# A change to a kernel

A Trainium2 kernel in Tile for eight cores. Each change is traced through the code before it is run; then its result is given, and at the end why.

## The inputs

From the reference program:

~~~python
kernel_name = 'mk_adj_preln_d2_adj_r2_860890'
~~~

The reference program's inputs, by name, type and shape, before any split over the cores:

~~~text
x: bfloat16 [2048, 256]
adj: bfloat16 [2048, 2048]
L0_gnn_W: bfloat16 [256, 256]
L0_gnn_attn_l: bfloat16 [256, 1]
L0_gnn_attn_r: bfloat16 [256, 1]
L1_gnn_W1: bfloat16 [256, 64]
L1_gnn_W2: bfloat16 [64, 64]
L1_gnn_W3: bfloat16 [256, 64]
L1_gnn_U1: bfloat16 [2, 256, 256]
L1_gnn_U2: bfloat16 [2, 256, 256]
L1_gnn_U3: bfloat16 [2, 256, 256]
L1_gnn_gamma: bfloat16 [256]
L1_gnn_beta: bfloat16 [256]
~~~

## The kernel

This version passes the check below. Lines that stand in the diff are not repeated here, as marked.

~~~python
import math
import numpy as np
import concourse.bass as bass
from concourse import mybir
from concourse.masks import make_identity
AF = mybir.ActivationFunctionType
OP = mybir.AluOpType
AX = mybir.AxisListType
# ... lines 9 to 16 stand in the diff
    return {"x": (eight, None), "adj": (eight, None)}
def kernel(tc, ins, outs):
    nc = tc.nc
    V, S, G, T = nc.vector, nc.scalar, nc.gpsimd, nc.tensor
    S.preload_act_table_set("natural_log_exp_and_others")
    with (
        tc.sbuf_pool(name="p", bufs=1) as p,
        tc.sbuf_pool(name="w2", bufs=2) as w2,
        tc.psum_pool(name="pb", bufs=3) as pb,
        tc.psum_pool(name="pa", bufs=2) as pa,
    ):
        def mk(shape, dt, name):
            return p.tile(shape, dt, name=name)
        def big(shape, dt=f32):
            return pb.tile(shape, dt, name="big")
        def sm(shape, dt=f32):
            return pa.tile(shape, dt, name="sm")
        as_, aall = mk([128, 4], f32, "as_"), mk([128, 8, 4], f32, "aall")
        hs, hall = mk([128, 2, W], bf, "hs"), mk([128, 8, 2, W], bf, "hall")
        xs, xall = mk([128, 2, W], bf, "xs"), mk([128, 8, 2, W], bf, "xall")
        xas, xaall = mk([128, 2, W], bf, "xas"), mk([128, 8, 2, W], bf, "xaall")
        ks = [mk([64, 256], bf, "ks%d" % s) for s in range(2)]
        kall = [mk([65, 8, 256], bf, "kall%d" % s) for s in range(2)]
        fbs, fball = mk([128, 2, 512], bf, "fbs"), mk([128, 8, 2, 512], bf, "fball")
        css, csall = mk([128, 16], f32, "css"), mk([128, 16], f32, "csall")
        os_, oall = mk([128, 2, 256], bf, "os_"), mk([128, 8, 2, 256], bf, "oall")
        shared = [t[:] for t in (aall, hall, xall, xaall, fball, csall)] + [k[0:64] for k in kall]
        with (
            tc.manual_schedule(engines={ET.PE, ET.DVE, ET.Activation}),
            tc.collective(replica_groups=[list(range(8))], shared_outs=shared, sems=8) as cc,
# ... lines 47 to 57 stand in the diff
            alr = mk([128, 2, 2], bf, "alr")
            W1, W3 = mk([128, 2, 64], bf, "W1"), mk([128, 2, 64], bf, "W3")
            Wm2 = mk([64, 64], bf, "Wm2")
            gam, bet = mk([128, 256], bf, "gam"), mk([128, 256], bf, "bet")
            U = [mk([128, 2, 2, 256], bf, "U%d" % k) for k in range(3)]
            ld = nc.sync.dma_start
            ld(out=x[:], in_=ins["x"].rearrange("(t p) d -> p t d", p=128))
            ld(out=Ws[:], in_=ins["L0_gnn_W"].rearrange("(b p) o -> p b o", p=128))
            for k, nm in enumerate(("L0_gnn_attn_l", "L0_gnn_attn_r")):
                ld(out=alr[:, :, k:k + 1], in_=ins[nm].rearrange("(b p) o -> p b o", p=128))
            for t in range(2):
                ld(out=adj[:, t, :], in_=ins["adj"][t * 128:(t + 1) * 128, :])
            ld(out=W1[:], in_=ins["L1_gnn_W1"].rearrange("(b p) o -> p b o", p=128))
            ld(out=Wm2[:], in_=ins["L1_gnn_W2"][:, :])
            ld(out=W3[:], in_=ins["L1_gnn_W3"].rearrange("(b p) o -> p b o", p=128))
            for k in range(3):
                ld(out=U[k][:], in_=ins["L1_gnn_U%d" % (k + 1)].rearrange("s (b p) o -> p s b o", p=128))
            ld(out=gam[:], in_=ins["L1_gnn_gamma"][:].partition_broadcast(128))
# ... lines 76 to 176 stand in the diff
            rj, F2 = mk([128, 16], f32, "rj"), mk([128, 16], f32, "F2")
# ... lines 178 to 189 stand in the diff
                t1 = w2.tile([128, 4, 256], bf, name="t1")
                for k in range(4):
# ... lines 192 to 243 stand in the diff
                    for b in range(2):
                        T.matmul(pk[:, k, 0:256], lhsT=w[:, b, :], rhs=xt[:, b, :], start=b == 0, stop=b == 1)
                    if k:
# ... lines 247 to 285 stand in the diff
                        j = 8 * c + k
                        T.matmul(ps[:, k, :], lhsT=kf[0:65, j * 128:(j + 1) * 128], rhs=q[0:65, t * 128:(t + 1) * 128], start=True, stop=True)
                    S.activation(eT[:, t, 8 * c:8 * c + 8, :], ps[:], AF.Exp)
                def total(t):
# ... lines 290 to 377 stand in the diff
            fbT = [mk([128, 4, 256], bf, "fbT%d" % s) for s in range(2)]
            cs = mk([128, 2], f32, "cs")
            st = {}
            def smoothing(s, src_all, own, width):
                def colsum():
                    V.tensor_reduce(cs[:], csall[:].rearrange("p (r f) -> p f r", r=8), AX.X, OP.add)
                if s == 0:
                    fill.append(colsum)
                for t in range(2):
                    def mm(j, t=t):
                        if j == 0:
                            st["ps"] = sm([128, width])
                        if j < 16:
                            T.matmul(st["ps"][:], lhsT=adjT[:, j, t * 128:(t + 1) * 128], rhs=src_all[:, j // 2, j % 2, 0:width], start=j == 0, stop=False)
                        else:
                            T.matmul(st["ps"][:], lhsT=idb[:], rhs=own[:, t, 0:width], start=False, stop=True)
                    for j in range(17):
                        fill.append(lambda j=j, mm=mm: mm(j))
                    def evac(t=t):
                        ps = st["ps"]
                        if s == 0:
                            V.tensor_scalar(rc[:, t, 0:1], ps[:, 256:257], 1e-12, None, OP.max)
                            V.tensor_scalar(rc[:, t, 1:2], cs[:, t:t + 1], 1.0, 1e-12, OP.add, OP.max)
                            V.reciprocal(rc[:, t, :], rc[:, t, :])
                    fill.append(evac)
                    for k in range(2):
                        def sc(t=t, k=k):
                            ps = st["ps"]
                            o = fbs if s == 0 else fb2
                            S.activation(o[:, t, k * 256:(k + 1) * 256], ps[:, k * 256:(k + 1) * 256] if s else ps[:, 0:256], AF.Copy, scale=rc[:, t, k:k + 1])
                        fill.append(sc)
                if s == 0:
                    fill.append(lambda: gather(fball[:], fbs[:]))
            def zpart(s, base):
                o = fbs if s == 0 else fb2
                for t in range(2):
                    def tr(t=t):
                        ps = sm([128, 4, 128], bf)
                        for b in range(4):
                            T.transpose(ps[:, b, :], o[:, t, b * 128:(b + 1) * 128], idb[:])
                        S.activation(fbT[s][:, :, t * 128:(t + 1) * 128], ps[:], AF.Copy)
                    fill.append(tr)
                    def zz(t=t):
                        ps = sm([128, 256])
                        for k in range(4):
# ... lines 423 to 475 stand in the diff
~~~

## The check

Each version is built for the chip and then run in the instruction-level simulator with its race detector on. The run must end, and the outputs must be finite and agree with the reference within bounds. A version can fail by a data race, a semaphore race, a deadlock, NaN or inf, wrong values, a read of memory that it has not written, or a refusal by the build. The simulator fills memory that was never written with NaN and refuses most reads of bytes that still belong to an earlier tile. Tile gives a tile its slot at its first write; tiles of one tag take their slots in the order in which the code first writes them, while other ready work may be reordered; a deadlock over slots is found when the kernel is built.

## Change 1, to the kernel above

~~~diff
--- before.py
+++ after.py
@@ -9,8 +9,8 @@
 ET = mybir.EngineType
 bf = mybir.dt.bfloat16
 f32 = mybir.dt.float32
-N_BIS = 9
-SPLIT = 9
+N_BIS = 8
+RANGE = math.log(20480.0)
 W = 258
 def input_shard_spec():
     eight = ("core_a", "core_b", "hbm")
@@ -47,11 +47,18 @@
         ):
             sems = list(cc.sems)
             def gather(dst, src):
+                waits.append(send(dst, src))
+                wait()
+            waits = []
+            def wait():
+                cc.wait_inc(*waits[0][:2], acquire=[waits[0][2]])
+                waits.pop(0)
+            def send(dst, src):
                 sem = sems.pop(0)
                 d = dst.rearrange("p r a b -> p r (a b)") if len(dst.shape) == 4 else dst
                 s = src.rearrange("p a b -> p (a b)") if len(src.shape) == 3 else src
                 n = cc.remote_dma_broadcast_einops(d, s, remote_sem=sem, repeat="R p f -> S p R f")
-                cc.wait_inc(sem, n, acquire=[dst])
+                return sem, n, dst
             x = mk([128, 2, 256], bf, "x")
             adj = mk([128, 2, 2048], bf, "adj")
             Ws = mk([128, 2, 256], bf, "Ws")
@@ -76,101 +83,109 @@
             ld(out=bet[:], in_=ins["L1_gnn_beta"][:].partition_broadcast(128))
             idf = mk([128, 128], f32, "idf")
             idb = mk([128, 128], bf, "idb")
+            idh = mk([128, N_BIS, 128], bf, "idh")
             make_identity(nc, idf[:])
-            V.tensor_copy(idb[:], idf[:])
             one = mk([128, 1], bf, "one")
-            V.memset(one[:], 1.0)
+            neg = mk([128, 1], bf, "neg")
+            sg = mk([128, 4], bf, "sg")
             eps = mk([128, 1], f32, "eps")
-            V.memset(eps[:], 1e-5)
-            for t in range(2):
-                V.memset(hs[:, t, 256:258], 1.0)
-                V.memset(xs[:, t, 256:258], 1.0)
-                V.memset(xas[:, t, 256:258], 1.0)
-            V.memset(as_[:, 3:4], 0.0)
-            for k in kall:
-                G.memset(k[64:65], 1.0)
-            cm = mk([128, N_BIS], f32, "cm")
-            cp = mk([128, N_BIS], f32, "cp")
-            for n in range(1, N_BIS):
-                G.memset(cm[:, n - 1:n], 2.0 ** -(n + 1))
-                G.memset(cp[:, n - 1:n], -(2.0 ** -(n + 1)))
-            G.memset(cm[:, N_BIS - 1:N_BIS], 2.0 ** -N_BIS)
-            G.memset(cp[:, N_BIS - 1:N_BIS], 0.0)
+            mid = mk([128, 1], f32, "mid")
+            G.memset(one[:], 1.0)
+            G.memset(neg[:], -1.0)
+            G.memset(sg[:], 0.0)
+            G.memset(eps[:], 1e-5)
+            G.memset(mid[:], -0.5 * RANGE)
+            for b in (hs, xs, xas):
+                G.memset(b[:, :, 256:258], 1.0)
+            G.memset(as_[:, 3:4], 0.0)
             fill = []
             def slot(k):
                 for _ in range(k):
                     if fill:
                         fill.pop(0)()
             def flush():
-                while fill:
-                    fill.pop(0)()
-            def ln_rstd(mv, nm):
-                rs = mk(list(mv.shape[:-1]), f32, nm + "rs")
-                S.activation(rs[:], mv[..., 1], AF.Ln, bias=eps[:])
-                S.activation(rs[:], rs[:], AF.Exp, scale=-0.5)
-                return rs
+                slot(len(fill))
             mv0 = mk([128, 2, 2], f32, "mv0")
             st0 = mk([128, 2, 6], f32, "st0")
             tmp0 = mk([128, 2, 256], f32, "tmp0")
             h0 = mk([128, 2, 256], bf, "h0")
-            for t in range(2):
-                V.bn_stats(st0[:, t, :], x[:, t, :])
-                V.bn_aggr(mv0[:, t, :], st0[:, t, :])
-            rs0 = ln_rstd(mv0, "l0")
+            rs0 = mk([128, 2], f32, "rs0")
             WT = mk([128, 2, 256], bf, "WT")
-            ps = sm([128, 2, 2, 128], bf)
+            Wa = mk([128, 2, 2], bf, "Wa")
+            h0T = mk([128, 2, 256], bf, "h0T")
+            V.bn_stats(st0[:, 0, :], x[:, 0, :])
+            V.bn_stats(st0[:, 1, :], x[:, 1, :])
+            V.bn_aggr(mv0[:, 0, :], st0[:, 0, :])
+            V.bn_aggr(mv0[:, 1, :], st0[:, 1, :])
+            V.tensor_copy(idb[:], idf[:])
+            S.activation(rs0[:], mv0[:, :, 1], AF.Ln, bias=eps[:])
+            S.activation(rs0[:], rs0[:], AF.Exp, scale=-0.5)
+            psw = sm([128, 2, 2, 128], bf)
             for t in range(2):
                 for b in range(2):
-                    T.transpose(ps[:, b, t, :], Ws[:, t, b * 128:(b + 1) * 128], idb[:])
+                    T.transpose(psw[:, b, t, :], Ws[:, t, b * 128:(b + 1) * 128], idb[:])
+            S.activation(WT[:], psw[:].rearrange("p b t i -> p b (t i)"), AF.Copy)
             for t in range(2):
                 V.tensor_scalar(tmp0[:, t, :], x[:, t, :], mv0[:, t, 0:1], 0.0, OP.subtract, OP.max)
-            S.activation(WT[:], ps[:].rearrange("p b t i -> p b (t i)"), AF.Copy)
-            V.tensor_scalar(h0[:, 0, :], tmp0[:, 0, :], rs0[:, 0:1], None, OP.mult)
-            V.tensor_scalar(h0[:, 1, :], tmp0[:, 1, :], rs0[:, 1:2], None, OP.mult)
-            Wa = mk([128, 2, 2], bf, "Wa")
             pw = sm([128, 2, 2])
             for b in range(2):
                 for o in range(2):
                     T.matmul(pw[:, b, :], lhsT=WT[:, o, b * 128:(b + 1) * 128], rhs=alr[:, o, :], start=o == 0, stop=o == 1)
             S.activation(Wa[:], pw[:], AF.Copy)
-            h0T = mk([128, 2, 256], bf, "h0T")
-            ps = sm([128, 2, 2, 128], bf)
-            for t in range(2):
+            ph0 = sm([128, 2, 2, 128], bf)
+            for t in range(2):
+                V.tensor_scalar(h0[:, t, :], tmp0[:, t, :], rs0[:, t:t + 1], None, OP.mult)
                 for b in range(2):
-                    T.transpose(ps[:, b, t, :], h0[:, t, b * 128:(b + 1) * 128], idb[:])
-            V.tensor_copy(h0T[:], ps[:].rearrange("p b t i -> p b (t i)"))
+                    T.transpose(ph0[:, b, t, :], h0[:, t, b * 128:(b + 1) * 128], idb[:])
+            V.tensor_copy(h0T[:], ph0[:].rearrange("p b t i -> p b (t i)"))
             pab = big([128, 2, 512])
             pa2 = sm([128, 2])
+            ph = big([128, 2, 512])
+            for b in range(2):
+                T.matmul(pab[:, 1, 0:256], lhsT=Wa[:, b, 1:2].to_broadcast([128, 128]), rhs=h0T[:, b, :], start=b == 0, stop=b == 1)
             for t in range(2):
                 for b in range(2):
                     T.matmul(pa2[:, t:t + 1], lhsT=h0T[:, b, t * 128:(t + 1) * 128], rhs=Wa[:, b, 1:2], start=b == 0, stop=b == 1)
-            for k in (1, 0):
-                for b in range(2):
-                    T.matmul(pab[:, k, 0:256], lhsT=Wa[:, b, k:k + 1].to_broadcast([128, 128]), rhs=h0T[:, b, :], start=b == 0, stop=b == 1)
-            a1b = mk([128, 256], f32, "a1b")
+            V.tensor_reduce(as_[:, 2:3], pab[:, 1, 0:256], AX.X, OP.max)
             V.tensor_copy(as_[:, 0:2], pa2[:])
-            V.tensor_reduce(as_[:, 2:3], pab[:, 1, 0:256], AX.X, OP.max)
-            gather(aall[:], as_[:])
-            S.activation(a1b[:], pab[:, 0, 0:256], AF.Copy)
-            ph = big([128, 2, 512])
+            waits.append(send(aall[:], as_[:]))
             for t in range(2):
                 for b in range(2):
                     T.matmul(ph[:, t, 0:256], lhsT=h0T[:, b, t * 128:(t + 1) * 128], rhs=Ws[:, b, :], start=b == 0, stop=b == 1)
-                if t:
-                    S.activation(hs[:, t, 0:256], ph[:, t, 0:256], AF.Copy)
+            V.tensor_copy(hs[:, 0, 0:256], ph[:, 0, 0:256])
+            S.activation(hs[:, 1, 0:256], ph[:, 1, 0:256], AF.Copy)
+            waits.append(send(hall[:], hs[:]))
+            wait()
+            wait()
+            for b in range(2):
+                T.matmul(pab[:, 0, 0:256], lhsT=Wa[:, b, 0:1].to_broadcast([128, 128]), rhs=h0T[:, b, :], start=b == 0, stop=b == 1)
+            a1b = mk([128, 256], f32, "a1b")
+            S.activation(a1b[:], pab[:, 0, 0:256], AF.Copy)
+            adjT = mk([128, 16, 256], bf, "adjT")
+            psT = [None, None]
+            def adjtr(g, t):
+                if t == 0:
+                    psT[g] = big([128, 8, 256], bf)
+                for k in range(8):
+                    j = 8 * g + k
+                    T.transpose(psT[g][:, k, t * 128:(t + 1) * 128], adj[:, t, j * 128:(j + 1) * 128], idb[:])
+            adjtr(0, 0)
+            adjtr(0, 1)
+            adjtr(1, 0)
+            adjtr(1, 1)
+            def adjev(q, eng):
+                src = psT[q // 2][:, 4 * (q % 2):4 * (q % 2) + 4, :]
+                if eng is V:
+                    V.tensor_copy(adjT[:, 4 * q:4 * q + 4, :], src)
                 else:
-                    V.tensor_copy(hs[:, t, 0:256], ph[:, t, 0:256])
-            gather(hall[:], hs[:])
-            adjT = mk([128, 16, 256], bf, "adjT")
-            for g in range(2):
-                ps = big([128, 8, 256], bf)
-                for k in range(8):
-                    for t in range(2):
-                        j = 8 * g + k
-                        T.transpose(ps[:, k, t * 128:(t + 1) * 128], adj[:, t, j * 128:(j + 1) * 128], idb[:])
-                V.tensor_copy(adjT[:, 8 * g:8 * g + 4, :], ps[:, 0:4, :])
-                S.activation(adjT[:, 8 * g + 4:8 * g + 8, :], ps[:, 4:8, :], AF.Copy)
+                    S.activation(adjT[:, 4 * q:4 * q + 4, :], src, AF.Copy)
+            adjev(0, V)
             xm1 = mk([128, 2, 256], f32, "xm1")
+            G.tensor_scalar(xm1[:], x[:], 1.0, None, OP.subtract)
+            for n in range(N_BIS):
+                G.tensor_scalar(idh[:, n, :], idf[:], 2.0 ** -(n + 2), None, OP.mult)
+            for k in kall:
+                G.memset(k[64:65], 1.0)
             a2x = mk([128, 1], f32, "a2x")
             bj = mk([128, 8, 2], f32, "bj")
             sp = mk([128, 256], f32, "sp")
@@ -178,12 +193,31 @@
             E2 = mk([128, 256], bf, "E2")
             V.tensor_reduce(a2x[:], aall[:, :, 2], AX.X, OP.max)
             V.tensor_scalar(sp[:], a1b[:], a2x[:], 0.0, OP.add, OP.max)
+            V.tensor_scalar(bj[:], aall[:, :, 0:2], a2x[:], None, OP.subtract)
             S.activation(E2[:], sp[:], AF.Exp, scale=-0.8)
-            V.tensor_scalar(bj[:], aall[:, :, 0:2], a2x[:], None, OP.subtract)
             bjf = bj[:].rearrange("p a b -> p (a b)")
             S.activation(rj[:], bjf, AF.Exp, scale=0.8)
             S.activation(F2[:], bjf, AF.Exp, scale=0.2)
-            V.tensor_scalar(xm1[:], x[:], 1.0, None, OP.subtract)
+            for q in range(1, 4):
+                adjev(q, S)
+            W1T = mk([64, 2, 128], bf, "W1T")
+            W12 = mk([128, 2, 64], bf, "W12")
+            psq = sm([64, 2, 128], bf)
+            for b in range(2):
+                T.transpose(psq[:, b, :], W1[:, b, :], idb[:])
+            S.activation(W1T[:], psq[:], AF.Copy)
+            pcs = big([128, 16])
+            for j in range(16):
+                for t in range(2):
+                    T.matmul(pcs[:, j:j + 1], lhsT=adj[:, t, j * 128:(j + 1) * 128], rhs=one[:], start=t == 0, stop=t == 1)
+            S.activation(css[:], pcs[:], AF.Copy)
+            pwq = big([128, 2, 64])
+            for b in range(2):
+                T.matmul(pwq[:, b, :], lhsT=W1T[:, b, :], rhs=Wm2[:], start=True, stop=True)
+            S.activation(W12[:], pwq[:], AF.Copy)
+            sem = sems.pop(0)
+            n = cc.remote_dma_broadcast_einops(csall[:], css[:], remote_sem=sem, rearrange="R p (S f) -> S p (R f)")
+            cc.wait_inc(sem, n, acquire=[csall[:]])
             po = [sm([128, 257]) for t in range(2)]
             t4 = mk([128, 16, 256], bf, "t4")
             for g in range(4):
@@ -192,52 +226,48 @@
                     j = 4 * g + k
                     V.tensor_scalar(t1[:, k, :], E2[:], rj[:, j:j + 1], F2[:, j:j + 1], OP.max, OP.mult)
                 V.tensor_tensor(t4[:, 4 * g:4 * g + 4, :], t1[:], adjT[:, 4 * g:4 * g + 4, :], OP.mult)
-            for t in range(2):
-                for j in range(16):
-                    T.matmul(po[t][:], lhsT=t4[:, j, t * 128:(t + 1) * 128], rhs=hall[:, j // 2, j % 2, 0:257], start=j == 0, stop=j == 15)
-            W1T = mk([64, 2, 128], bf, "W1T")
-            W12 = mk([128, 2, 64], bf, "W12")
-            ps = big([64, 2, 128], bf)
-            for b in range(2):
-                T.transpose(ps[:, b, :], W1[:, b, :], idb[:])
-            V.tensor_copy(W1T[:], ps[:])
-            pw = big([128, 2, 64])
-            for b in range(2):
-                T.matmul(pw[:, b, :], lhsT=W1T[:, b, :], rhs=Wm2[:], start=True, stop=True)
-            V.tensor_copy(W12[:], pw[:])
-            pcs = big([128, 16])
-            for j in range(16):
-                for t in range(2):
-                    T.matmul(pcs[:, j:j + 1], lhsT=adj[:, t, j * 128:(j + 1) * 128], rhs=one[:], start=t == 0, stop=t == 1)
+                for j in range(4 * g, 4 * g + 4):
+                    for t in range(2):
+                        T.matmul(po[t][:], lhsT=t4[:, j, t * 128:(t + 1) * 128], rhs=hall[:, j // 2, j % 2, 0:257], start=j == 0, stop=j == 15)
             x1 = mk([128, 2, 256], f32, "x1")
             rd = mk([128, 2], f32, "rd")
             mv1 = mk([128, 2, 2], f32, "mv1")
             st1 = mk([128, 2, 6], f32, "st1")
-            nmr = mk([128, 2], f32, "nmr")
             rs1 = mk([128, 2], f32, "rs1")
             xT = mk([128, 2, 256], bf, "xT")
+            ez = mk([128, 2, 256], f32, "ez")
+            rl = mk([128, 2, 256], f32, "rl")
             qT = [mk([65, 256], bf, "qT%d" % s) for s in range(2)]
-            for t in range(2):
+            TT = range(2)
+            for t in TT:
                 V.tensor_scalar(rd[:, t:t + 1], po[t][:, 256:257], 1e-9, None, OP.add)
-                V.reciprocal(rd[:, t:t + 1], rd[:, t:t + 1])
-                ez = w2.tile([128, 256], f32, name="ez")
-                rl = w2.tile([128, 256], f32, name="rl")
-                S.activation(ez[:], po[t][:, 0:256], AF.Exp, scale=rd[:, t:t + 1])
-                S.activation(rl[:], po[t][:, 0:256], AF.Relu, scale=rd[:, t:t + 1])
-                V.scalar_tensor_tensor(ez[:], ez[:], 1.0, xm1[:, t, :], OP.min, OP.add)
-                V.tensor_tensor(x1[:, t, :], ez[:], rl[:], OP.add)
+            V.reciprocal(rd[:], rd[:])
+            for t in TT:
+                S.activation(ez[:, t, :], po[t][:, 0:256], AF.Exp, scale=rd[:, t:t + 1])
+            V.scalar_tensor_tensor(rl[:, 1, :], po[1][:, 0:256], rd[:, 1:2], xm1[:, 1, :], OP.mult, OP.add)
+            S.activation(rl[:, 0, :], po[0][:, 0:256], AF.Relu, scale=rd[:, 0:1])
+            V.scalar_tensor_tensor(ez[:, 0, :], ez[:, 0, :], 1.0, xm1[:, 0, :], OP.min, OP.add)
+            V.tensor_tensor(rl[:, 1, :], rl[:, 1, :], xm1[:, 1, :], OP.max)
+            V.tensor_tensor(x1[:, 0, :], ez[:, 0, :], rl[:, 0, :], OP.add)
+            V.scalar_tensor_tensor(x1[:, 1, :], ez[:, 1, :], 1.0, rl[:, 1, :], OP.min, OP.add)
+            for t in TT:
                 V.bn_stats(st1[:, t, :], x1[:, t, :])
+            for t in TT:
                 V.bn_aggr(mv1[:, t, :], st1[:, t, :])
                 S.activation(rs1[:, t:t + 1], mv1[:, t, 1:2], AF.Ln, bias=eps[:])
                 S.activation(rs1[:, t:t + 1], rs1[:, t:t + 1], AF.Exp, scale=-0.5)
-            for t in range(2):
-                tmp = w2.tile([128, 256], f32, name="ez")
-                V.tensor_scalar(tmp[:], x1[:, t, :], mv1[:, t, 0:1], 0.0, OP.subtract, OP.max)
-                V.tensor_scalar(xs[:, t, 0:256], tmp[:], rs1[:, t:t + 1], None, OP.mult)
+            for t in TT:
+                V.tensor_scalar(ez[:, t, :], x1[:, t, :], mv1[:, t, 0:1], 0.0, OP.subtract, OP.max)
+            for t in TT:
+                V.tensor_scalar(xs[:, t, 0:256], ez[:, t, :], rs1[:, t:t + 1], None, OP.mult)
+            def xtr(src, dst, t):
                 ps = sm([128, 2, 128], bf)
                 for b in range(2):
-                    T.transpose(ps[:, b, :], xs[:, t, b * 128:(b + 1) * 128], idb[:])
-                S.activation(xT[:, :, t * 128:(t + 1) * 128], ps[:], AF.Copy)
+                    T.transpose(ps[:, b, :], src[:, t, b * 128:(b + 1) * 128], idb[:])
+                if t:
+                    V.tensor_copy(dst[:, :, t * 128:(t + 1) * 128], ps[:])
+                else:
+                    S.activation(dst[:, :, t * 128:(t + 1) * 128], ps[:], AF.Copy)
             def kq(s, xt):
                 pk = big([64, 2, 512])
                 for k, w in enumerate((W3, W12)):
@@ -247,39 +277,36 @@
                         S.activation(qT[s][0:64], pk[:, k, 0:256], AF.Copy)
                     else:
                         V.tensor_copy(ks[s][:], pk[:, k, 0:256])
+            for t in TT:
+                xtr(xs, xT, t)
             kq(0, xT)
-            gather(kall[0][0:64], ks[0][:])
-            gather(xall[:], xs[:])
+            waits.append(send(kall[0][0:64], ks[0][:]))
+            waits.append(send(xall[:], xs[:]))
+            wait()
+            wait()
             x1b = mk([128, 2, 256], f32, "x1b")
-            V.tensor_tensor(x1b[:], x1[:], bet[:, None, :].to_broadcast([128, 2, 256]), OP.add)
-            V.tensor_copy(css[:], pcs[:])
-            sem = sems.pop(0)
-            n = cc.remote_dma_broadcast_einops(csall[:], css[:], remote_sem=sem, rearrange="R p (S f) -> S p (R f)")
-            cc.wait_inc(sem, n, acquire=[csall[:]])
-            def attend(s, xx, dst):
+            G.tensor_tensor(x1b[:], x1[:], bet[:, None, :].to_broadcast([128, 2, 256]), OP.add)
+            eT = mk([128, 2, 16, 128], bf, "eT")
+            def attend(s, xx, finish):
                 nm = "a%d" % s
                 q = qT[s]
                 kf = kall[s][:].rearrange("p r i -> p (r i)")
-                m = mk([128, 2], f32, nm + "m")
                 nmx = mk([128, 2], bf, nm + "nmx")
                 mx = mk([128, 2, 2], f32, nm + "mx")
-                eT = mk([128, 2, 16, 128], bf, "eT")
-                c9 = mk([128, 2], f32, nm + "c9")
-                lr = mk([128, 2], f32, nm + "lr")
-                th = [mk([128, 1], f32, nm + "th%d" % t) for t in range(2)]
-                wm = mk([128, 2, N_BIS], f32, nm + "wm")
-                wd = mk([128, 2, N_BIS], f32, nm + "wd")
-                def rowmax(t, c):
+                nc9 = mk([128, 2], f32, nm + "nc9")
+                F = mk([128, 4], f32, nm + "F")
+                def row(t, c):
                     ps = big([128, 1024])
                     for h in range(2):
                         T.matmul(ps[:, h * 512:(h + 1) * 512], lhsT=q[0:64, t * 128:(t + 1) * 128], rhs=kf[0:64, c * 1024 + h * 512:c * 1024 + (h + 1) * 512], start=True, stop=True)
+                    return ps
+                def rowmax(t, c, ps):
                     V.tensor_reduce(mx[:, t, c:c + 1], ps[:], AX.X, OP.max)
-                def maxrow(t):
-                    V.tensor_tensor(m[:, t:t + 1], mx[:, t, 0:1], mx[:, t, 1:2], OP.max)
-                    V.tensor_scalar(nmx[:, t:t + 1], m[:, t:t + 1], -1.0, None, OP.mult)
+                def negmax(t):
+                    V.tensor_scalar(nmx[:, t:t + 1], mx[:, t, 0:1], mx[:, t, 1:2], -1.0, OP.max, OP.mult)
                     ps = sm([128, 128])
                     T.matmul(ps[:], lhsT=nmx[:, t:t + 1].to_broadcast([128, 128]), rhs=idb[:], start=True, stop=True)
-                    S.activation(q[64:65, t * 128:(t + 1) * 128], ps[64:65, :], AF.Copy)
+                    return ps
                 def expT(t, c):
                     ps = big([128, 8, 128])
                     for k in range(8):
@@ -290,88 +317,107 @@
                     ps = sm([128, 1])
                     for j in range(16):
                         T.matmul(ps[:], lhsT=eT[:, t, j, :], rhs=one[:], start=j == 0, stop=j == 15)
-                    S.activation(lr[:, t:t + 1], ps[:], AF.Ln, scale=0.1 / 2048)
-                    tb1 = w2.tile([128, 1], bf, name="tb1_%d" % t)
-                    S.activation(tb1[:], lr[:, t:t + 1], AF.Exp, scale=0.5)
-                    V.tensor_scalar(c9[:, t:t + 1], ps[:], 0.9, None, OP.mult)
-                    return tb1
-                def tables(t):
-                    S.activation(th[t][:], lr[:, t:t + 1], AF.Exp, scale=0.5)
-                    S.activation(wm[:, t, :], cm[:], AF.Exp, scale=lr[:, t:t + 1])
-                    S.activation(wd[:, t, :], cp[:], AF.Exp, scale=lr[:, t:t + 1])
-                    V.tensor_tensor(wd[:, t, :], wd[:, t, :], wm[:, t, :], OP.subtract)
-                dg = [None, None]
-                mask = [None, None]
-                tbs = [None, None]
-                def bcast(t, tb1):
-                    T.matmul(dg[t][:, 1, 0:128], lhsT=tb1[:].to_broadcast([128, 128]), rhs=idb[:], start=True, stop=True)
-                    tbs[t] = w2.tile([128, 128], bf, name="tb%d" % t)
-                    S.activation(tbs[t][:], dg[t][:, 1, 0:128], AF.Copy)
-                def half(t, h, final=False):
-                    j0, j1 = ((0, SPLIT), (SPLIT, 16))[h]
-                    if h == 0:
-                        mask[t] = w2.tile([128, 16, 128], bf, name="mask%d" % t)
-                    V.tensor_tensor(mask[t][:, j0:j1, :], eT[:, t, j0:j1, :], tbs[t][:, None, :].to_broadcast([128, j1 - j0, 128]), OP.is_ge)
-                    if not final:
-                        for j in range(j0, j1):
-                            T.matmul(dg[t][:, 0, 0:128], lhsT=eT[:, t, j, :], rhs=mask[t][:, j, :], start=j == 0, stop=j == 15)
-                def update(t, n):
-                    junk = w2.tile([128, 128], f32, name="junk")
-                    F = w2.tile([128, 1], f32, name="F%d" % t)
-                    v = w2.tile([128, 1], f32, name="v%d" % t)
-                    tb1 = w2.tile([128, 1], bf, name="tb1_%d" % t)
-                    V.tensor_tensor_reduce(junk[:], dg[t][:, 0, 0:128], idf[:], 1.0, 0.0, OP.mult, OP.add, F[:])
-                    V.tensor_scalar(v[:], F[:], c9[:, t:t + 1], wd[:, t, n - 1:n], OP.is_ge, OP.mult)
-                    V.scalar_tensor_tensor(tb1[:], v[:], wm[:, t, n - 1:n], th[t][:], OP.add, OP.mult)
+                    S.activation(nc9[:, t:t + 1], ps[:], AF.Copy, scale=-0.9)
+                ps00, ps01, ps10, ps11 = row(0, 0), row(0, 1), row(1, 0), row(1, 1)
+                rowmax(0, 0, ps00)
+                rowmax(0, 1, ps01)
+                pn = negmax(0)
+                S.activation(q[64:65, 0:128], pn[64:65, :], AF.Copy)
+                expT(0, 0)
+                rowmax(1, 0, ps10)
+                expT(0, 1)
+                rowmax(1, 1, ps11)
+                pn = negmax(1)
+                slot(FILL0)
+                mk1 = [w2.tile([128, 16, 128], bf, name="mf%d" % t) for t in TT]
+                def uni(t, c):
+                    V.tensor_scalar(mk1[t][:, 8 * c:8 * c + 8, :], eT[:, t, 8 * c:8 * c + 8, :], math.exp(-0.5 * RANGE), None, OP.is_ge)
+                dg = [None]
+                def sl(h):
+                    return slice(64 * h, 64 * h + 64)
+                def fmm(t, h, m, j0, j1):
+                    for j in range(j0, j1):
+                        T.matmul(dg[0][sl(h), t, 0:64], lhsT=eT[:, t, j, sl(h)], rhs=m[:, j, :], start=j == 0, stop=j == 15)
+                def uf(t, c):
+                    for h in TT:
+                        fmm(t, h, mk1[t][:, :, sl(h)], 8 * c, 8 * c + 8)
+                uni(0, 0)
+                V.tensor_copy(q[64:65, 128:256], pn[64:65, :])
+                uni(0, 1)
+                expT(1, 0)
+                expT(1, 1)
+                dg[0] = big([128, 2, 512])
+                for h in TT:
+                    fmm(0, h, mk1[0][:, :, sl(h)], 0, 16)
+                total(0)
+                kb = [big([128, 2, 512]) for t in TT]
+                tbs = [None] * 4
+                def upd(i, n):
+                    t, h = i // 2, i % 2
+                    junk = w2.tile([128, 64], f32, name="junk")
+                    V.tensor_tensor_reduce(junk[sl(h)], dg[0][sl(h), t, 0:64], idf[sl(h), sl(h)], 1.0, 0.0, OP.mult, OP.add, F[sl(h), i:i + 1])
+                    S.activation(sg[sl(h), i:i + 1], F[sl(h), i:i + 1], AF.Sign, bias=nc9[sl(h), t:t + 1])
+                    T.matmul(kb[t][:, h, 0:64], lhsT=sg[:, i:i + 1].to_broadcast([128, 128]), rhs=idh[:, n - 1, sl(h)], start=n == 1, stop=True)
                     if n < N_BIS:
-                        V.scalar_tensor_tensor(th[t][:], v[:], wm[:, t, n - 1:n], th[t][:], OP.add, OP.mult)
-                    bcast(t, tb1)
-                def apply(t):
-                    me = w2.tile([128, 16, 128], bf, name="me%d" % t)
-                    ps = sm([128, 257])
-                    for h in range(2):
-                        half(t, h, final=True)
-                        j0, j1 = ((0, SPLIT), (SPLIT, 16))[h]
-                        V.tensor_tensor(me[:, j0:j1, :], mask[t][:, j0:j1, :], eT[:, t, j0:j1, :], OP.mult)
-                        for j in range(j0, j1):
-                            T.matmul(ps[:], lhsT=me[:, j, :], rhs=xx[:, j // 2, j % 2, 0:257], start=j == 0, stop=j == 15)
-                    rr = w2.tile([128, 1], f32, name="rr%d" % t)
-                    V.reciprocal(rr[:], ps[:, 256:257])
-                    S.activation(dst[:, t, 0:256], ps[:, 0:256], AF.Copy, scale=rr[:])
-                rowmax(0, 0)
-                rowmax(0, 1)
-                rowmax(1, 0)
-                maxrow(0)
-                expT(0, 0)
-                rowmax(1, 1)
-                expT(0, 1)
-                maxrow(1)
-                expT(1, 0)
-                tb = total(0)
-                dg[0] = big([128, 2, 512])
-                bcast(0, tb)
-                expT(1, 1)
-                tables(0)
-                half(0, 0)
-                tb = total(1)
-                dg[1] = big([128, 2, 512])
-                bcast(1, tb)
-                tables(1)
-                for n in range(1, N_BIS + 1):
-                    if n > 1:
-                        half(0, 0)
-                        update(1, n - 1)
-                    half(0, 1)
+                        tbs[i] = w2.tile([128, 64], bf, name="tb%d" % i)
+                        o = tbs[i][:]
+                    else:
+                        if h == 0:
+                            tbs[t] = w2.tile([128, 128], bf, name="tbf%d" % t)
+                        o = tbs[t][:, sl(h)]
+                    S.activation(o, kb[t][:, h, 0:64], AF.Exp, scale=RANGE, bias=mid[:])
+                def mask(i, n):
+                    t, h = i // 2, i % 2
+                    m = w2.tile([128, 16, 64], bf, name="m%d" % i)
+                    V.tensor_tensor(m[:], eT[:, t, :, sl(h)], tbs[i][:, None, :].to_broadcast([128, 16, 64]), OP.is_ge)
+                    fmm(t, h, m, 0, 16)
+                    if n == N_BIS:
+                        T.matmul(kb[t][:, h, 0:64], lhsT=neg[:].to_broadcast([128, 128]), rhs=idh[:, n - 1, sl(h)], start=False, stop=True)
+                uni(1, 0)
+                upd(0, 1)
+                upd(1, 1)
+                uni(1, 1)
+                for h in TT:
+                    fmm(1, h, mk1[1][:, :, sl(h)], 0, 16)
+                total(1)
+                for n in range(2, N_BIS + 1):
+                    mask(0, n)
+                    if n == 2:
+                        upd(2, 1)
+                    upd(3, n - 1)
                     slot(FILL)
-                    half(1, 0)
-                    update(0, n)
-                    half(1, 1)
+                    mask(1, n)
+                    upd(0, n)
                     slot(FILL)
-                apply(0)
-                update(1, N_BIS)
-                apply(1)
-            FILL = 4
-            xa2 = mk([128, 2, 256], bf, "xa2")
+                    mask(2, n)
+                    upd(1, n)
+                    slot(FILL)
+                    mask(3, n)
+                    upd(2, n)
+                    slot(FILL)
+                ap = [None, None]
+                fm = [w2.tile([128, 16, 128], bf, name="mf%d" % t) for t in TT]
+                me = [w2.tile([128, 16, 128], bf, name="me%d" % t) for t in TT]
+                def fmask(t, c):
+                    j = slice(8 * c, 8 * c + 8)
+                    V.tensor_tensor(fm[t][:, j, :], eT[:, t, j, :], tbs[t][:, None, :].to_broadcast([128, 8, 128]), OP.is_ge)
+                def fmul(t, c):
+                    j = slice(8 * c, 8 * c + 8)
+                    V.tensor_tensor(me[t][:, j, :], fm[t][:, j, :], eT[:, t, j, :], OP.mult)
+                    if c == 0:
+                        ap[t] = sm([128, 257])
+                    for j in range(8 * c, 8 * c + 8):
+                        T.matmul(ap[t][:], lhsT=me[t][:, j, :], rhs=xx[:, j // 2, j % 2, 0:257], start=j == 0, stop=j == 15)
+                fmask(0, 0)
+                upd(3, N_BIS)
+                fmul(0, 0)
+                fmask(0, 1)
+                fmul(0, 1)
+                fmask(1, 0)
+                fmul(1, 0)
+                fmask(1, 1)
+                fmul(1, 1)
+                finish(ap)
             rc = mk([128, 2, 2], f32, "rc")
             ZA = mk([128, 2, 256], f32, "ZA")
             fb2 = mk([128, 2, 512], bf, "fb2")
@@ -423,53 +469,58 @@
                             T.matmul(ps[:], lhsT=fbT[s][:, k, t * 128:(t + 1) * 128], rhs=U[k // 2][:, s, k % 2, :], start=k == 0, stop=k == 3)
                         V.tensor_tensor(ZA[:, t, :], ps[:], base[:, t, 0:256], OP.add)
                     fill.append(zz)
+            def finish0(ap):
+                rr = mk([128, 2], f32, "rr0")
+                for t in TT:
+                    V.reciprocal(rr[:, t:t + 1], ap[t][:, 256:257])
+                    S.activation(xas[:, t, 0:256], ap[t][:, 0:256], AF.Copy, scale=rr[:, t:t + 1])
+            FILL, FILL0 = 1, 12
             smoothing(0, xall, xs, 257)
             zpart(0, xs)
-            attend(0, xall, xas)
+            attend(0, xall, finish0)
+            xaT = mk([128, 2, 256], bf, "xaT")
+            for t in TT:
+                xtr(xas, xaT, t)
+            kq(1, xaT)
+            waits.append(send(kall[1][0:64], ks[1][:]))
+            zx = []
+            for t in TT:
+                pz = big([128, 2, 512])
+                for k in (1, 0):
+                    for b in range(2):
+                        T.matmul(pz[:, k, 0:256], lhsT=xaT[:, b, t * 128:(t + 1) * 128], rhs=U[2][:, k, b, :], start=b == 0, stop=b == 1)
+                S.activation(xas[:, t, 0:256], pz[:, 1, 0:256], AF.Copy)
+                zx.append(pz)
+            waits.append(send(xaall[:], xas[:]))
+            wait()
+            wait()
             flush()
-            xaT = mk([128, 2, 256], bf, "xaT")
-            def xtr(src, dst):
-                for t in range(2):
-                    ps = sm([128, 2, 128], bf)
-                    for b in range(2):
-                        T.transpose(ps[:, b, :], src[:, t, b * 128:(b + 1) * 128], idb[:])
-                    if t:
-                        S.activation(dst[:, :, t * 128:(t + 1) * 128], ps[:], AF.Copy)
-                    else:
-                        V.tensor_copy(dst[:, :, t * 128:(t + 1) * 128], ps[:])
-            xtr(xas, xaT)
-            kq(1, xaT)
-            gather(kall[1][0:64], ks[1][:])
-            gather(xaall[:], xas[:])
-            def zxa(t, s, xt):
-                ps = sm([128, 256])
-                for b in range(2):
-                    T.matmul(ps[:], lhsT=xt[:, b, t * 128:(t + 1) * 128], rhs=U[2][:, s, b, :], start=b == 0, stop=b == 1)
-                V.tensor_tensor(ZA[:, t, :], ps[:], ZA[:, t, :], OP.add)
+            for t in TT:
+                V.tensor_tensor(ZA[:, t, :], zx[t][:, 0, 0:256], ZA[:, t, :], OP.add)
             smoothing(1, fball, fbs, 512)
             zpart(1, ZA)
-            for t in range(2):
-                fill.append(lambda t=t: zxa(t, 0, xaT))
-            slot(8)
-            attend(1, xaall, xa2)
-            flush()
-            xa2T = mk([128, 2, 256], bf, "xa2T")
-            xtr(xa2, xa2T)
-            mv = mk([128, 2, 2], f32, "mv2")
-            stt = mk([128, 2, 6], f32, "st2")
-            for t in range(2):
-                zxa(t, 1, xa2T)
-                V.bn_stats(stt[:, t, :], ZA[:, t, :])
-                V.bn_aggr(mv[:, t, :], stt[:, t, :])
-            rs = ln_rstd(mv, "l2")
-            for t in range(2):
-                y = w2.tile([128, 256], f32, name="ez")
-                V.tensor_scalar(y[:], ZA[:, t, :], mv[:, t, 0:1], rs[:, t:t + 1], OP.subtract, OP.mult)
-                V.tensor_tensor(y[:], y[:], gam[:], OP.mult)
-                V.tensor_tensor(os_[:, t, :], y[:], x1b[:, t, :], OP.add)
-        with tc.collective(replica_groups=[list(range(8))], shared_outs=[oall[:]], sems=1, stream="out") as cc:
-            n = cc.remote_dma_broadcast_einops(oall[:].rearrange("p r a b -> p r (a b)"), os_[:].rearrange("p a b -> p (a b)"), remote_sem=cc.sems[0], repeat="R p f -> S p R f")
-            cc.wait_inc(cc.sems[0], n, acquire=[oall[:]])
+            def finish1(ap):
+                flush()
+                rr = mk([128, 2], f32, "rr1")
+                mv = mk([128, 2, 2], f32, "mv2")
+                stt = mk([128, 2, 6], f32, "st2")
+                rs = mk([128, 2], f32, "rs2")
+                for t in TT:
+                    V.reciprocal(rr[:, t:t + 1], ap[t][:, 256:257])
+                    V.scalar_tensor_tensor(ZA[:, t, :], ap[t][:, 0:256], rr[:, t:t + 1], ZA[:, t, :], OP.mult, OP.add)
+                    V.bn_stats(stt[:, t, :], ZA[:, t, :])
+                    V.bn_aggr(mv[:, t, :], stt[:, t, :])
+                    S.activation(rs[:, t:t + 1], mv[:, t, 1:2], AF.Ln, bias=eps[:])
+                    S.activation(rs[:, t:t + 1], rs[:, t:t + 1], AF.Exp, scale=-0.5)
+                for t in TT:
+                    V.tensor_scalar(ez[:, t, :], ZA[:, t, :], mv[:, t, 0:1], rs[:, t:t + 1], OP.subtract, OP.mult)
+                    V.tensor_tensor(ez[:, t, :], ez[:, t, :], gam[:], OP.mult)
+                    V.tensor_tensor(os_[:, t, :], ez[:, t, :], x1b[:, t, :], OP.add)
+            attend(1, xaall, finish1)
+        with tc.collective(replica_groups=[list(range(8))], shared_outs=[oall[:, :, 0], oall[:, :, 1]], sems=2, stream="out") as cc:
+            for t in range(2):
+                n = cc.remote_dma_broadcast_einops(oall[:, :, t], os_[:, t], remote_sem=cc.sems[t], repeat="R p f -> S p R f")
+                cc.wait_inc(cc.sems[t], n, acquire=[oall[:, :, t]])
         ov = outs[0].rearrange("(r t p) d -> p r t d", p=128, t=2)
-        for hlf, eng in enumerate((nc.sync, nc.scalar)):
-            eng.dma_start(out=ov[:, hlf * 4:hlf * 4 + 4], in_=oall[:, hlf * 4:hlf * 4 + 4])
+        for t, eng in enumerate((nc.sync, nc.scalar)):
+            eng.dma_start(out=ov[:, :, t], in_=oall[:, :, t])
~~~

### Trace

1. The diff, in order.
- Constants: `N_BIS` goes 9 to 8, `SPLIT` leaves, `RANGE` enters.
- `gather` splits into `send`/`wait` over a list `waits`; eight semaphores in `sems`.
- Setup: new `idh`, `neg`, `sg`, `mid`; memsets move to GpSimd; `cm`, `cp` leave.
- Front end: `psw`, `pw`, `ph0`, `pa2` in tag `sm`; `pab`, `ph`, `psT` in tag `big`; `css` is sent earlier.
- First attention: `po` takes both `sm` slots, matmuls go per group; `ez`, `rl` become fixed tiles.
- `attend` is rewritten: 64-row halves, `dg`, `kb`, masks `mf`, `m0`..`m3`, `me`, outputs `ap`, callback `finish`.
- Tail: `finish0`, `finish1`, `FILL, FILL0 = 1, 12`; the output gather splits over two semaphores.

2. Semaphores. The `sems.pop(0)` calls are `aall`, `hall`, `csall`, `kall[0]`, `xall`, `fball`, `kall[1]`, `xaall`: eight, against `sems=8`. Does the FIFO `waits` mix destinations? Each pair of sends is followed by two `wait()`, and the `gather(fball[:], fbs[:])` in the fill list runs in the `flush()` after such a pair, with the list empty. Each wait meets its own semaphore, so this closes.

3. New small operands. `sg` is the full-height stationary operand while only `sg[sl(h), i]` is written; `G.memset(sg[:], 0.0)` gives the other half zeros. `kall` rows 64 get 1.0 from GpSimd before `expT` reads them. `rl[:, 1, :]` and `ez` are written before they are read. GpSimd touches SBUF only in the printed lines: `xm1`, `idh`, `x1b`. No uninitialised read appears here.

4. Accumulation flags. `dg[0][sl(h), t, 0:64]` puts the halves on partitions 0–63 and 64–127, with `t` choosing the bank. The Trainium skill's PSUM page says a first matmul clears bits over its bank and the quadrants it writes, so halves do not clear each other. `kb[t][:, h, 0:64]` uses a bank per `h`, with `start=n == 1`. The `dg` halves are sound.

5. Tag `big`, three slots of two banks. `ps00`, `ps01`, `ps10` fill them; does `row(1, 1)` stall for ever? It needs `rowmax(0, 0, ps00)`, which waits only on matmuls already issued, so a slot returns. Later `dg[0]` and `kb[0]`, `kb[1]` take all three, after the `expT` tiles are read out by ScalarE; the bisection allocates no other `big`. `pk` then two `pz` are three, and `pk` is drained. The tag holds.

6. Tag `sm`, two slots, first `attend`. The fill list after `smoothing(0, ...)` is: `colsum` 1, then per `t` 17 `mm`, 1 `evac`, 2 `sc`, then `gather`: 1 + 2·20 + 1 = 42; `zpart` adds 4, making 46. Consumed: `slot(FILL0)` 12, then `for n in range(2, N_BIS + 1)` makes 7 trips of four `slot(FILL)`, which is 28, in all 40. Item 40 is `sc` for t=1, k=0; item 41, `sc` for t=1, k=1, stays queued.
 So the smoothing tile of t=1 still owns a slot when `ap[0]` takes the other. Does `ap[1]` hang? It needs `ap[0]` released. The readers of `ap[0]` in `finish0` are `V.reciprocal(rr[:, 0:1], ...)` and the ScalarE copy for t=0. On VectorE the instructions ahead of them are `fmask(1, 1)` and the products of `fmul`, which need `eT`, `tbs` and `fm`, not `ap[1]`. So `ap[0]` drains and `ap[1]` takes its slot: a stall only. After that `xtr` needs one slot at a time until `flush()` runs item 41.

7. Intermediate `sm` tiles in that `attend`. The second `pn` lives across `slot(12)`, which runs `colsum` and 11 `mm`, opening one smoothing tile: two live. `V.tensor_copy(q[64:65, 128:256], pn[64:65, :])` frees `pn` before `total(0)` is written, and `total(0)` is freed by its ScalarE read before `total(1)`. In the loop, the t=0 smoothing tile is finished before t=1 opens, and no `sm` other than the smoothing ones is asked for.

8. Tag `sm`, second `attend`. `flush()` emptied the list beforehand. `smoothing(1, ...)` adds no `colsum` and no `gather`; `fill.append(evac)` is outside the `if`, so per `t` it is 20 and in all 40. `zpart(1, ZA)` appends `tr`, `zz`, `tr`, `zz`: 44. The removed `slot(8)` no longer helps. Consumed: 12 + 7·4 = 40. All of smoothing is done, and the four `zpart` items remain.
 Then `fmul(0, 0)` writes `ap[0] = sm(...)` and `fmul(1, 0)` writes `ap[1] = sm(...)`: both slots are taken.

9. `finish1(ap)` starts with `flush()`. Its first item is `tr` for t=0: `ps = sm([128, 4, 128], bf)` with four TensorE transposes. Which release can give it a slot? `ap[0]` and `ap[1]` are read only by `V.reciprocal(rr[:, t:t + 1], ap[t][:, 256:257])` and `V.scalar_tensor_tensor(ZA[:, t, :], ap[t][:, 0:256], ...)`, written after `flush()`.

10. Could those reads run first? PE, DVE and Activation are under `manual_schedule`, so VectorE meets `zz`'s `V.tensor_tensor(ZA[:, t, :], ps[:], base[:, t, 0:256], OP.add)` before them. Data forbids it as well: the `scalar_tensor_tensor` for t=0 reads the `ZA[:, 0, :]` that `zz` for t=0 writes. That `zz` needs matmuls reading `fbT[1]`, which `tr` fills. So `tr` waits for a slot, the slot waits for the `ap[0]` read, that read waits for `zz`, and `zz` waits for `tr`. `ap[1]` is in the same position. The difference from step 6 is that `finish0` has no `flush()` ahead of its reads.

11. Remaining places: the output split uses `cc.sems[t]` with its own destination for each `t`, and the last DMAs read matching halves. Nothing competes there.

12. Weighing: the slot cycle in `finish1` does not depend on timing; the counts 44 against 40, and two live `ap` tiles in a two-slot tag, fix it. The build should find it before any run. Residual doubt is small: every `slot` and `sm` call in `attend`, and the tail, is printed. The forecast is a deadlock.

Verdict before the run: it deadlocks (chance of passing: 4 in 100).

### Result

The version deadlocked.

~~~text
concourse.bass_interp.DeadlockException: Deadlock detected!
Tile sm_2462 (needed by I-2463, InstMatmult from kernel.py::463) is waiting for a slot of tag 'sm' (without tag= or offset=, a tile's tag is its name) of pool 'pa' (bufs=2); all of that tag's slots are held by sm_2422, sm_2443.
If the tiles on a line above must be live at the same time, raise bufs= for their tag or give some of them another tag.
Core 0, ins I-2464, InstMatmult from kernel.py::463 deadlocked waiting for instruction I-2463, InstMatmult from kernel.py::463 to start in instruction I-2464
Core 0, ins I-2465, InstMatmult from kernel.py::463 deadlocked waiting for instruction I-2463, InstMatmult from kernel.py::463 to start in instruction I-2465
Core 0, ins I-2467, InstActivation from kernel.py::464 deadlocked waiting for instruction I-2463, InstMatmult from kernel.py::463 to complete in instruction I-2467
Core 0, ins I-2467, InstActivation from kernel.py::464 deadlocked waiting for instruction I-2464, InstMatmult from kernel.py::463 to complete in instruction I-2467
Core 0, ins I-2467, InstActivation from kernel.py::464 deadlocked waiting for instruction I-2465, InstMatmult 
~~~

## Why change 1 failed

Another version passed the same check. Against the failing version (the hunks that bear on the fault; 7 others are left out):

~~~diff
--- before.py
+++ after.py
@@ -395,6 +404,7 @@
                     mask(3, n)
                     upd(2, n)
                     slot(FILL)
+                flush()
                 ap = [None, None]
                 fm = [w2.tile([128, 16, 128], bf, name="mf%d" % t) for t in TT]
                 me = [w2.tile([128, 16, 128], bf, name="me%d" % t) for t in TT]
@@ -494,13 +504,12 @@
             waits.append(send(xaall[:], xas[:]))
             wait()
             wait()
-            flush()
+            wait()
             for t in TT:
                 V.tensor_tensor(ZA[:, t, :], zx[t][:, 0, 0:256], ZA[:, t, :], OP.add)
             smoothing(1, fball, fbs, 512)
             zpart(1, ZA)
             def finish1(ap):
-                flush()
                 rr = mk([128, 2], f32, "rr1")
                 mv = mk([128, 2, 2], f32, "mv2")
                 stt = mk([128, 2, 6], f32, "st2")
~~~

The message's rule: a tile of tag `sm` waits for one of the two slots (`bufs=2`) of pool `pa`. Counted back from the header of the last hunk of change 1 (`+469`), line 463 is the `T.transpose` of `tr` and line 464 its `S.activation`, so `sm_2462` is the `ps` of `tr`. The holders, `sm_2422` and `sm_2443`, are `ap[0]` and `ap[1]` of the second `attend`. The ids fit: between the first two tiles lie 20 instructions (16 matmuls, two `fmask`, two `fmul` products), and between the second and third 18. `tr` has four transposes and a ScalarE copy, as I-2463 to I-2467 suggest.

`smoothing(1, ...)` and `zpart(1, ZA)` queue 44 items; `slot(FILL0)` and 28 `slot(FILL)` run 40. The four `zpart` items reach `flush()` at the head of `finish1`, while both `ap` tiles are unread. Their readers follow it, and `V.scalar_tensor_tensor(ZA[:, t, :], ...)` also needs the `ZA` that `zz` writes. `tr` waits for a slot, the slot for that read, the read for `zz`, `zz` for `tr`.

The repair adds `flush()` before `ap = [None, None]` and deletes the one in `finish1`, so the queued tiles finish before `ap` takes slots. That cures the cycle. The other changed line belongs to the same move: with the first `attend` now flushing too, the later `flush()` is replaced by a third `wait()`. The send that this `wait()` pairs with must stand in a hunk that is left out, since the printed `gather` takes its own entry off `waits`.

In the first passing kernel `apply` read its `ps` before returning, and `flush()` came after `attend(1, xaall, xa2)`.

On a chip. The build stops while the instructions are being ordered, so no program exists and nothing reaches a chip.

The trace in hindsight. The forecast was right, by the right cause. Steps 8 to 10 decided it: 44 queued against 40 consumed, both `sm` slots held by `ap[0]` and `ap[1]`, and `flush()` ahead of their readers. Recounted, these agree with the code, and the message's tag, slot count and instruction pattern agree with them. Step 6's 46 against 40, with item 41 an `sc`, also recounts correctly. No step rested on left-out lines. The result settles the doubt in step 12 and shows that the slot pressure of step 6 did not stop the build earlier.

To carry over. When a change makes PSUM tiles outlive the function that fills them, or calls a queue of deferred work between their writes and reads, count the items still queued at that point and the tiles of that tag already held against its `bufs`.
